# A change to a kernel

A Trainium2 kernel in raw Bass. Each change is traced through the code before it is run; then its result is given, and at the end why.

## The inputs

The reference program's inputs, by name, type and shape:

~~~text
L0_attn_hidden_states: float32 [8, 256, 256]
L0_attn_Wi: float32 [256, 256]
L0_attn_Wf: float32 [256, 256]
L0_attn_Wg: float32 [256, 256]
L0_attn_g_norm_weight: float32 [256]
L0_attn_Wo: float32 [256, 256]
L0_ffn_gate_w: float32 [8, 256]
L0_ffn_router_bias: float32 [8]
L0_ffn_W1: float32 [8, 256, 176]
L0_ffn_W3: float32 [8, 256, 176]
L0_ffn_W2: float32 [8, 176, 256]
L0_ffn_sw1: float32 [352, 256]
L0_ffn_sw3: float32 [352, 256]
L0_ffn_sw2: float32 [256, 352]
L1_attn_Wq: float32 [256, 256]
L1_attn_bq: float32 [256]
L1_attn_Wk: float32 [256, 256]
L1_attn_bk: float32 [256]
L1_attn_Wv: float32 [256, 256]
L1_attn_bv: float32 [256]
L1_attn_Wo: float32 [256, 256]
L1_attn_bo: float32 [256]
L1_ffn_gate_w: float32 [256, 16]
L1_ffn_expert_bias: float32 [16]
L1_ffn_shared_gate_w: float32 [256, 128]
L1_ffn_shared_up_w: float32 [256, 128]
L1_ffn_shared_down_w: float32 [128, 256]
L1_ffn_experts_gate_up: float32 [16, 256, 256]
L1_ffn_experts_down: float32 [16, 128, 256]
~~~

## The kernel

This version passes the check below. Parts that the changes do not touch are left out, as marked.

~~~python
import numpy as np
import concourse.bass as bass
from concourse import mybir
from contextlib import ExitStack
F32 = mybir.dt.float32
F16 = mybir.dt.float16
I32 = mybir.dt.int32
U32 = mybir.dt.uint32
ALU = mybir.AluOpType
ACT = mybir.ActivationFunctionType
# ... lines 11 to 16 stand in the diff
ROW = D + LINE
TOKEN, OWNER = D, D + 1
R = 8
SPACE = 2048 + P
B, S = 8, 256
BT = S // P
T = B * S
NTT = T // P
GT = 4
NG = NTT // GT
GW = GT * P
EPS = 1e-5
HEADS = 4
HD = D // HEADS
SCORE_SCALE = 0.5
BIG = 1.0e30
def turns(tiles, q):
    return len(range(q, tiles, R))
def rows_due(m, j, q):
    return turns(j + 1, q) + sum(1 for i in range(q, j + 1, R) if i >= m.FULL)
def list_chunks(m):
    full = [(0, 0, m.FIRST, 0)] if m.FIRST else []
    full += [(0, i, min(LINE, m.FULL - i), i) for i in range(m.FIRST, m.FULL, LINE)]
    return full + [(1, 0, m.E, m.FULL)]
def pair_turned(m, a):
    first = a + (m.TURNED if a == m.FULL else m.PLACES)
    return range(first, min(a + 2 + m.PLACES, m.TILES))
class Moe:
    def __init__(self, experts, hidden, shared, first=0, turned=2, lag=1, out_lag=2, places=2):
        self.E, self.H, self.SH = experts, hidden, shared
        self.TURNED, self.LAG, self.OUT_LAG, self.PLACES = turned, lag, out_lag, places
        assert out_lag >= 2 * lag and out_lag % 2 == 0 and turned <= places
        self.FIRST = first
# ... lines 50 to 58 stand in the diff
MAXE = 16
Q = 32
def macaron_kernel(nc, a, out):
    ctx = ExitStack()
    with ctx:
        def sb(name, shape, dt=F32):
            return ctx.enter_context(nc.sbuf_tensor(name, shape, dt))
        def sem(name):
            return ctx.enter_context(nc.semaphore(name))
# ... lines 68 to 71 left out
        ident = sb("ident", [P, P])
# ... lines 73 to 80 left out
        spare = sb("spare", [P, MOE1.TILES])
# ... lines 82 to 85 left out
        w13_at = sb("w13", [P, KD * MOE1.E * 2 * MOE1.H])
        w2_at = sb("w2", [P, MOE1.E * D])
        LAYERS = {}
        for n, m in (("f0", MOE0), ("f1", MOE1)):
            w2 = w2_at[:, :].rearrange("p (k e d) -> p k e d", k=len(m.KH), e=m.E)
            LAYERS[n] = dict(
                m=m,
# ... lines 93 to 99 stand in the diff
            )
        hw = {n: sb("h_" + n, [P, KD, D]) for n in ("wf", "wi", "wg", "wo")}
        hnorm = sb("h_norm", [P, KD])
        aw = {n: sb("a_" + n, [P, KD, D]) for n in ("wq", "wk", "wv", "wo")}
        abq = sb("a_bq", [P, KD])
        abk = sb("a_bk", [P, KD])
# ... lines 106 to 117 left out
        class Carve:
            def __init__(self):
                self.at = 0
            def __call__(self, *shape, dt=F32, parts=P):
                size = 1
                for s in shape:
                    size *= s
                cols = -(-size * (2 if dt == F16 else 4) // 4)
                ap = arena[0:parts, self.at:self.at + cols]
                self.at += -(-cols // LINE) * LINE
                assert self.at <= ARENA, self.at
                if dt != F32:
                    ap = ap.bitcast(dt)
                if len(shape) == 1:
                    return ap
                names = "abcd"[:len(shape)]
                return ap.rearrange(f"p ({' '.join(names)}) -> p {' '.join(names)}",
                                    **{n: s for n, s in zip(names[1:], shape[1:])})
# ... lines 136 to 165 left out
        f_diag = c(3, HALF)
        f_spread = c(2, HALF)
# ... lines 168 to 171 left out
        f_dest = c(4)
        f_eid = c(2, 48, dt=I32)
        f_start = c(3, 48, dt=I32)
        f_moved = c(2, MAXE)
        f_list1 = c(2)
        f_diag1 = c(2, 8)
# ... lines 178 to 191 stand in the diff
        xsT += [c(KD, P) for _ in range(2)]
        sg += [c(MOE1.H) for _ in range(2)]
# ... lines 194 to 199 stand in the diff
        g_si = [c(GW) for _ in range(KD)]
        g_t1 = [c(GW) for _ in range(KD)]
        g_o = [c(GW) for _ in range(KD)]
        g_so = [c(GW) for _ in range(KD)]
        g_sq = c(2, KD, GW)
        g_gw = [c(GW) for _ in range(KD)]
# ... lines 206 to 208 left out
        g_t = c(2, KD, GW)
        c = Carve()
        c.at = tiles_at
# ... lines 212 to 221 left out
        bank = [ctx.enter_context(nc.psum_tensor(f"bank{i}", [P, 512], F32)) for i in range(8)]
        x_rows = nc.dram_tensor("slot_rows", (MAXE * SPACE, ROW), F32, kind="Internal").ap()
        y_slots = nc.dram_tensor("result_slots", (MOE1.TILES * P, D), F32, kind="Internal").ap()
        y_rows = {n: nc.dram_tensor(n + "_result_rows", (2 * T + L["m"].TILES * P, D), F32, kind="Internal").ap()
                  for n, L in LAYERS.items()}
        x_in = [sem(f"x_in{g}") for g in range(NG)]
        loads = {}
        order = [("const", [(ident, a["ident"]), (ones, a["ones"]), (ones16, a["ones16"]),
                            (before16, a["before16"]), (iota, a["iota"]),
                            (tokens16, a["tokens16"]), (spare, a["spare"])])]
        for n in ("f0", "h", "f1", "a"):
            if n in LAYERS:
                L = LAYERS[n]
                order.append((n + "_router", [(L["router"][:, :, 0:L["m"].E], a[n + "_router"]), (L["bias"], a[n + "_bias"])]))
                order.append((n + "_shared", [(L["s1"], a[n + "_s1"]), (L["s3"], a[n + "_s3"]), (L["s2"], a[n + "_s2"])]))
# ... lines 237 to 243 stand in the diff
                order.append(("h", [(hw[k], a["h_" + k]) for k in hw] + [(hnorm, a["h_norm"])]))
            else:
                order.append(("a", [(aw[k], a["a_" + k]) for k in aw]
                              + [(abq, a["a_bq"]), (abk, a["a_bk"]), (abv, a["a_bv"]), (abo, a["a_bo"])]))
        for name, parts in order:
            loads[name] = (sem("in_" + name), 16 * len(parts))
        def load_now(eng, name):
            for dst, src in dict(order)[name]:
                full = dst[tuple(slice(None) for _ in dst.shape)]
# ... lines 253 to 266 left out
        def count(name, total):
            if name not in made:
                made[name], left_at[name] = sem(name), 0
            got = Count(made[name], left_at[name])
# ... lines 271 to 275 left out
        UNITS = [(0, 2), (2, 4), (4, 6), (6, 8), (8, 12), (12, 16)]
        def stage(number, kind, prev):
# ... lines 278 to 286 left out
            lists = {}
            if mixes:
                m = LAYERS[kind]["m"]
                nk, tiles = len(m.KS), m.TILES
                totals |= dict(combined1=NTT, slotted=NG, rl_psum=NG, rl_copied=NG, lg_psum=NG, scored=NG,
                               route=ROUTE_STEPS + 3 * (tiles // 4) + (FIRST_STEPS if m.FIRST else 0), both=NG, carried=NG, pos_psum=NG, listed=1, list_psum=1, experts=1, starts=1,
                               up=NG * nk, silu=NG * nk, hid=NG * nk, down=NTT, shared_added=NTT)
                if prev is None:
                    totals |= dict(ends=1, filled=16 * m.E)
                totals |= dict(dest=tiles // 4)
                totals |= {k: tiles for k in ("r_xT_psum", "r_xT", "r_up", "r_silu", "r_hid", "r_hT_psum",
                                              "r_hT", "r_down", "r_y")}
                if m.FIRST:
# ... lines 300 to 305 stand in the diff
                totals |= dict(ms_psum=NG, ms_rows=NG, ms_back=NG, ms=NG, rms=NG, o_psum=NTT)
            else:
                totals |= dict(q_psum=B, q=B * KD, k_psum=B, k=B * KD, v_psum=B, v=B, s_psum=B * KD,
                               f_psum=B * KD, fT=B * KD, o_psum=B, bo=B, exp=B * 2 * HEADS, pm=B * 2 * HEADS)
                totals |= {k: B * HEADS for k in ("mx", "nm", "ri", "pT_psum")}
                totals |= dict(pT0=B * KD, pT1=B * KD)
            got = {k: count(k, n) for k, n in totals.items()}
            got |= {k: [count(f"{k}{q}", n) for q, n in enumerate(each)] for k, each in lists.items()}
            got |= dict(kind=kind, prev=prev, mixes=mixes, nd=nd, x_new=count(f"x_new{number % 2}", NTT))
            return got
        stages, prev = [], None
        kinds = ["f0", "h", "f0", "f1", "a", "f1"]
        for number, kind in enumerate(kinds):
# ... lines 319 to 342 left out
        def down_bank(s, g, half):
            held = g - HELD[s["kind"]]
            if s["kind"] == "f1":
                return bank[((2, 4), (6, 7), (6, 7), (4, 5))[g][half]]
            return bank[(6, 7)[half] if held < 0 or held % 2 == 0 else (4, 5)[half]]
        def gate_bank(g, k, c):
            return bank[2 + (3 * KD * g + KD * k + c) % 4]
        def beside_choice(g):
# ... lines 351 to 356 stand in the diff
            return bank[6][:, 0:2 * LAYERS[s["kind"]]["m"].FIRST]
        def known(j):
            return isinstance(j, int)
        def after(j, n):
            return not known(j) or j >= n
        def sequences(body):
# ... lines 363 to 368 left out
        def _(sp):
            x_dram = a["x"].rearrange("(g t p) d -> g p t d", g=NG, p=P)
            def load_x(g):
                sp.dma_start(X[:, g * GT:(g + 1) * GT, :], x_dram[g]).then_inc(x_in[g], 16)
            load_x(0)
            load_now(sp, "const")
            sp.wait_ge(zeros_set, 1)
            load_x(1)
            sp.wait_ge(routers_set, len(LAYERS))
# ... lines 378 to 382 left out
            sp.wait_ge(*loads["f0_shared"])
            for name in ("h", "f1_router", "f1_shared", "a"):
                load_now(sp, name)
            for n, s in enumerate(stages):
                if not s["mixes"]:
                    continue
                tiles = LAYERS[s["kind"]]["m"].TILES
                E = LAYERS[s["kind"]]["m"].E
                if s["prev"] is None:
                    sp.wait_ge(*s["ends"](1))
                    _, ends = nc.values_load_multi_w_load_instructions(
                        f_end[0:1, 0:E], engines=(mybir.EngineType.SP,), min_val=0, max_val=E * SPACE - P,
                        skip_runtime_bounds_check_because="an expert has at most as many rows as there are tokens")
                    for e in range(E):
                        sp.dma_start(x_rows[bass.ds(ends[e], P), :], zeros[:, :]).then_inc(s["filled"].sem, 16)
                m = LAYERS[s["kind"]]["m"]
                rows = [{}, {}, {}]
                def starts(which, first, n, at):
                    _, got = nc.values_load_multi_w_load_instructions(
                        f_start[0:1, which, first:first + n], engines=(mybir.EngineType.SP,), min_val=0,
                        max_val=E * SPACE - P,
                        skip_runtime_bounds_check_because="the vector engine has limited them to the regions")
                    for k in range(n):
                        rows[which][first + k] = got[k]
                def load_rows(j):
                    q = j % R
                    if m.FIRST and j == m.FIRST:
                        sp.wait_ge(*s["starts"](1))
                    for chunk in list_chunks(m):
                        if chunk[3] == j:
                            starts(*chunk)
                    if j == 0:
                        if s["prev"] is None:
                            sp.wait_ge(*s["filled"](16 * E))
                        sp.wait_ge(*s["rows_out"][0](16 * 2 * GT * (NG - 1)))
                    if m.FIRST and j == m.FULL:
                        starts(2, 0, E, 0)
# ... lines 420 to 426 stand in the diff
                        sp.dma_start(xs[:, q, :], x_rows[bass.ds(rows[0][j], P), :]).then_inc(s["row_in"][q].sem, 16)
                    else:
                        e = j - m.FULL
                        kept = x_rows[bass.ds(rows[2][e], HALF), :] if m.FIRST else x_rows[e * SPACE:e * SPACE + HALF, :]
# ... lines 431 to 439 stand in the diff
                second = y_rows[s["kind"]][T:2 * T, :].rearrange("(u t p) d -> u p t d", t=2, p=P)
                for u in range(2 * NG):
                    sp.dma_start(XN[:, 2 * u:2 * u + 2, 0:D], first[u]).then_inc(s["y_in"][u].sem, 16)
                    sp.dma_start(Y2[:, 2 * u:2 * u + 2, :], second[u]).then_inc(s["y_in"][u].sem, 16)
                if s["prev"] is None:
                    for e in range(MAXE):
                        sp.dma_start(x_rows[e * SPACE:(e + 1) * SPACE, :].rearrange("(t p) d -> p t d", p=P),
                                     zeros[:, :].unsqueeze(1).broadcast_to((P, SPACE // P, ROW))
                                     ).then_inc(regions_zero[e // MOE0.E], 16)
                if s["kind"] == "f0" and stages[n + 1]["kind"] == "f1":
                    load_now(sp, "f1_experts")
            last = stages[-1]
            out_t = out.rearrange("(u t p) d -> u p t d", t=2, p=P)
            for u in range(2 * NG):
                sp.wait_ge(*last["x_new"](2 * (u + 1)))
                sp.dma_start(out_t[u], X[:, 2 * u:2 * u + 2, :]).then_inc(out_stored, 16)
            sp.wait_ge(out_stored, 16 * 2 * NG)
        @block.gpsimd
        def _(pool):
# ... lines 459 to 465 left out
            def in_turn(s, g, t):
                if early(s) and g == 0:
                    pool.wait_ge(*s["prev"]["s_psum"](12 + t))
                elif s["kind"] == "f0":
# ... lines 470 to 473 left out
                    elif g == 3 and t == 2:
                        pool.wait_ge(*s["down"](GT))
# ... lines 476 to 480 left out
            for n, s in enumerate(stages):
                if not s["mixes"]:
                    continue
                tiles = LAYERS[s["kind"]]["m"].TILES
# ... lines 485 to 494 left out
                for j in range(tiles):
                    if j % 4 == 0:
                        pool.wait_ge(*s["dest"](j // 4 + 1))
                    pool.wait_ge(*s["r_y"](j + 1))
# ... lines 499 to 508 left out
        def _(act):
# ... lines 510 to 520 left out
            def unit_stdev(s, n):
                first, end = UNITS[n]
                act.wait_ge(*s["aggr"](n + 1))
                act.activation(sd[:, first:end], mv[:, first:end, 1], ACT.Sqrt, bias=epsc[:, :]).then_inc(s["stdev"].sem, 1)
# ... lines 525 to 529 left out
            def copy_pair(s, g, h, b):
                act.wait_ge(*s["xT_psum"](2 * g + h + 1))
                at = (GT * g + 2 * h) * P
                act.activation(XT[:, :, at:at + 2 * P], bank[b][:, :].rearrange("p (k n) -> p k n", k=KD),
                               ACT.Copy).then_inc(s["xT"].sem, 1)
# ... lines 535 to 537 left out
            def logits(s, g):
                act.wait_ge(*s["rl_psum"](g + 1))
                act.activation(lgT, logits_bank(s, g)[:, 0:P], ACT.Copy).then_inc(s["rl_copied"].sem, 1)
# ... lines 541 to 546 left out
            def mixture(s):
                L = LAYERS[s["kind"]]
                m = L["m"]
                nk = len(m.KS)
                def shared_silu(n):
                    kp = m.KS[n % nk]
# ... lines 553 to 555 left out
                    act.activation(f_sg[n % 2][0:kp, :], bank[2 + n % 2][0:kp, :], ACT.Silu).then_inc(s["silu"].sem, 1)
# ... lines 557 to 583 left out
                def xT(j):
                    act.wait_ge(*s["r_xT_psum"](j + 1))
                    if j >= places:
                        act.wait_ge(*s["r_up"](j - places + 1))
                    act.activation(xsT[j % places], of_tile(0, j, D).rearrange("p (k n) -> p k n", k=KD),
                                   ACT.Copy).then_inc(s["r_xT"].sem, 1)
                def silu(j):
                    act.wait_ge(*s["r_up"](j + 1))
                    if j >= places:
                        act.wait_ge(*s["r_hid"](j - places + 1))
                    act.activation(sg[j % places][:, 0:m.H], of_tile(2, j, m.H), ACT.Silu).then_inc(s["r_silu"].sem, 1)
                def y(j):
                    q, r = j % R, j // R
                    act.wait_ge(*s["r_down"](j + 1))
                    if j >= R:
                        act.wait_ge(*s["y_out"][q](16 * r))
                    act.activation(ys[q], of_tile(6, j, D), ACT.Copy).then_inc(s["r_y"].sem, 1)
                def full_tile(j):
                    silu(j)
                    xT(j + m.TURNED)
                    if j >= m.OUT_LAG:
                        y(j - m.OUT_LAG)
                def split_pair(a):
                    b = a + 1
                    silu(a)
                    silu(b)
                    y(a - m.OUT_LAG)
# ... lines 611 to 622 stand in the diff
                    shared_silu(n)
            def recurrence(s):
                def forget(g):
                    for c in range(KD):
                        n = KD * g + c
                        act.wait_ge(*s["f_psum"](n + 1))
# ... lines 629 to 632 left out
                def squares(g):
# ... lines 634 to 636 left out
                    act.activation(g_rows, bank[1][:, 0:P], ACT.Copy).then_inc(s["ms_rows"].sem, 1)
# ... lines 638 to 641 left out
                def gate(g, c):
# ... lines 643 to 649 left out
                    act.activation(g_gw[c], gate_bank(g, 2, c)[:, :], ACT.Copy, scale=hnorm[:, c:c + 1]).then_inc(s["gw"].sem, 1)
# ... lines 651 to 685 left out
            def attention(s):
# ... lines 687 to 707 left out
                def copy_pT(b, c):
# ... lines 709 to 711 left out
                    act.activation(pT[0], bank[4][:, :].rearrange("p (k n) -> p k n", k=2),
                                   ACT.Copy).then_inc(s["pT0"].sem, 1)
                def features(b, c, side):
                    act.wait_ge(*s["f_psum"](KD * b + c + 1))
                    act.activation(fT[:, side, c, :], bank[6][:, c * S:(c + 1) * S], ACT.Copy).then_inc(s["fT"].sem, 1)
# ... lines 717 to 769 left out
        def _(pe):
# ... lines 771 to 781 left out
            def transpose_pairs(s, g, banks):
                for h in range(2):
                    if g:
                        pe.wait_ge(*s["xT"](2 * (g - 1) + h + 1))
                    transpose_pair(s, g, h, banks[h])
            def logits(s, g):
                L = LAYERS[s["kind"]]
                pe.wait_ge(*s["xT"](2 * (g + 1)))
# ... lines 790 to 798 left out
            def logits_back(s, g):
# ... lines 800 to 804 left out
                pe.transpose(scores_bank(s, g)[:, 0:P], lgT, ident[:, :]).then_inc(s["lg_psum"].sem, 1)
# ... lines 806 to 817 left out
            def mixture(s):
                L = LAYERS[s["kind"]]
                m = L["m"]
                E, nk = m.E, len(m.KS)
                def shared_up(n):
                    g, c = n // nk, n % nk
                    kp = m.KS[c]
# ... lines 825 to 831 left out
                def shared_down(g):
# ... lines 833 to 836 left out
                    for h in range(2):
# ... lines 838 to 841 left out
                        for t in (2 * h, 2 * h + 1):
# ... lines 843 to 846 left out
                            last.then_inc(s["down"].sem, 1)
# ... lines 848 to 855 left out
                def first_lists():
                    pe.wait_ge(*s["first_listed"](1))
                    pe.matmul(first_bank(s), ones[:, :], f_diag1[:, :, 0:m.FIRST].rearrange("p c j -> p (c j)"),
                              start=True, stop=True, skip_group_check=True).then_inc(s["first_psum"].sem, 1)
# ... lines 860 to 887 left out
                if nk > 1:
# ... lines 889 to 893 left out
                    pe.wait_ge(*s["experts"](1))
# ... lines 895 to 901 left out
                def xT(j):
                    q = j % R
                    pe.wait_ge(*s["row_in"][q](16 * rows_due(m, j, q)))
                    if j >= 2:
                        pe.wait_ge(*s["r_xT"](j - 1))
                    for k in range(KD):
                        last = pe.transpose(of_tile(0, j, D)[:, k * P:(k + 1) * P], xs[:, q, k * P:(k + 1) * P], ident[:, :])
                    last.then_inc(s["r_xT_psum"].sem, 1)
                chosen = [{}, {}]
                def experts(which, first, n, at):
                    _, got = nc.values_load_multi_w_load_instructions(
                        f_eid[0:1, which, first:first + n], engines=(mybir.EngineType.PE,), min_val=0, max_val=E - 1,
                        skip_runtime_bounds_check_because="the vector engine has limited them to the experts")
                    for k in range(n):
                        chosen[which][first + k] = got[k]
                def whose(j):
                    if j < m.FULL:
                        return [(slice(0, P), bass.ds(chosen[0][j], 1))]
                    e = j - m.FULL
                    return [(slice(0, HALF), bass.ds(chosen[1][e], 1)), (slice(HALF, P), slice(e, e + 1))]
                def up(j):
                    pe.wait_ge(*s["r_xT"](j + 1))
                    if j >= 2:
                        pe.wait_ge(*s["r_hid"](j - 1))
# ... lines 926 to 931 left out
                    last.then_inc(s["r_up"].sem, 1)
                def hid(j):
                    pe.wait_ge(*s["r_hid"](j + 1))
                    if j >= 2:
                        pe.wait_ge(*s["r_hT"](j - 1))
# ... lines 937 to 939 left out
                    last.then_inc(s["r_hT_psum"].sem, 1)
                def down(j):
                    pe.wait_ge(*s["r_hT"](j + 1))
                    if j >= 2:
                        pe.wait_ge(*s["r_y"](j - 1))
                    elif j == 1 and m.FIRST:
                        pe.wait_ge(*s["experts"](1))
                    for k, kp in enumerate(m.KH):
                        for lanes, e in whose(j):
                            last = pe.matmul(of_tile(6, j, D)[lanes], hT[j % places][0:kp, k, lanes],
                                             L["w2"][k][:, e, :], start=(k == 0), stop=(k == len(m.KH) - 1))
                    last.then_inc(s["r_down"].sem, 1)
                def full_tile(j):
                    up(j)
                    if m.FIRST and j == 1:
                        tile_lists()
                    for chunk in list_chunks(m):
                        if chunk[3] and chunk[3] == j + 3:
                            if chunk[3] == m.FIRST:
                                pe.wait_ge(*s["experts"](1))
                            experts(*chunk)
                    xT(j + m.TURNED)
                    if j >= m.LAG:
                        hid(j - m.LAG)
                    if j >= m.OUT_LAG:
                        down(j - m.OUT_LAG)
                def split_pair(a):
                    b = a + 1
                    early_hid = range(a - m.LAG, a) if a == m.FULL else ()
                    late = m.LAG > 1
                    up(a)
                    up(b)
                    if not late:
                        for j in early_hid:
                            hid(j)
                    down(a - m.OUT_LAG)
                    if a > m.FULL or late:
                        down(b - m.OUT_LAG)
                    for j in pair_turned(m, a):
                        xT(j)
                    if late:
                        hid(a - m.LAG)
                        hid(b - m.LAG)
                    else:
                        if a == m.FULL:
# ... lines 985 to 1006 stand in the diff
                for g in range(HELD[s["kind"]], NG):
                    shared_down(g)
            def recurrence(s):
                loaded(pe, "h")
                released = [s["in_"], s["in_"], s["si"], s["si"], s["gw"], s["gw"]]
                def product(g, k, c):
# ... lines 1013 to 1021 left out
                def next_pair(g, h):
                    pe.wait_ge(*s["xT"](2 * g + h))
                    transpose_pair(s, g, h, 0)
                def project(g):
                    pe.wait_ge(*s["xT"](2 * (g + 1)))
# ... lines 1027 to 1051 left out
                def squares_back(g):
                    pe.wait_ge(*s["ms_rows"](g + 1))
                    pe.transpose(bank[1][:, P:2 * P], g_rows, ident[:, :]).then_inc(s["ms_back"].sem, 1)
# ... lines 1055 to 1075 left out
            def attention(s):
# ... lines 1077 to 1084 left out
                def queries(b):
                    pe.wait_ge(*s["xT"](b + 1))
# ... lines 1087 to 1089 left out
                def keys(b):
                    pe.wait_ge(*s["q"](KD * (b + 1)))
                    g, at = ripe(b - 1, 1)
                    if at == 3 and 0 <= g < EARLY:
                        pe.wait_ge(*follows["xT"](2 * (g + 1)))
                    project(b, "wk", s["k_psum"])
                def values(b, side):
                    pe.wait_ge(*s["xT"](b + 1))
# ... lines 1098 to 1154 left out
                def step(b, side):
                    for c in range(KD):
# ... lines 1157 to 1166 left out
                        if b in TRANSPOSED_AT:
                            pe.wait_ge(*s["xT"](2 * TRANSPOSED_AT[b] + c))
# ... lines 1169 to 1178 left out
                        if at == 2 and 0 <= g <= EARLY:
                            if g:
                                placed(follows, g)
                            else:
                                pe.wait_ge(*s["xT"](2 * NG))
# ... lines 1184 to 1210 left out
        def _(dve):
            def constants():
# ... lines 1213 to 1217 left out
                dve.tensor_scalar(upper[:, :], tokens[:, 0:1], float(HALF), None, ALU.is_gt).then_inc(numbers_set, 1)
                dve.tensor_scalar(past_first[:, :], region[:, :], float(HALF), None, ALU.add).then_inc(numbers_set, 1)
# ... lines 1220 to 1223 left out
            def shared_add(s, g):
                for h in range(2):
                    dve.wait_ge(*s["down"](GT * g + 2 * (h + 1)))
# ... lines 1227 to 1264 left out
            def unit(s, n):
                first, end = UNITS[n]
# ... lines 1267 to 1294 left out
            def routing(s):
                L = LAYERS[s["kind"]]
# ... lines 1297 to 1335 left out
                                          ALU.add).then_inc(s["both"].sem, 1)
# ... lines 1337 to 1378 left out
                def tile_lists():
# ... lines 1380 to 1407 left out
                    dve.tensor_tensor(f_diag, ident[:, 0:HALF].unsqueeze(1).broadcast_to((P, 3, HALF)),
                                      f_list[:, :].unsqueeze(2).broadcast_to((P, 3, HALF)), ALU.mult).then_inc(s["listed"].sem, 1)
                lists = lists_bank(s)[:, 0:3 * HALF].rearrange("p (c j) -> p c j", c=3)
                spans = ((0, m.FULL), (2 * m.FULL, 2 * m.FULL + E))
                left = (m.FIRST, 0)
                def copy_lists():
# ... lines 1414 to 1423 left out
                    last.then_inc(s["experts"].sem, 1)
                fixed, split = f_fixed[:, :, 0:E], f_lane[:, :, m.FULL:NT]
                def limits():
                    (_, full), (at, end) = spans
                    dve.wait_ge(*s["experts"](1))
# ... lines 1429 to 1433 left out
                def lanes():
# ... lines 1435 to 1438 left out
                def dest(b):
                    js, qs = slice(4 * b, 4 * (b + 1)), slice(4 * (b % 2), 4 * (b % 2 + 1))
                    dve.wait_ge(*s["r_xT_psum"](4 * (b + 1)))
                    chain(dve.tensor_tensor(f_mine, xs[:, qs, OWNER], f_lane[:, 0, js], ALU.is_equal))
                    chain(dve.scalar_tensor_tensor(f_dest, f_mine, float(-T), xs[:, qs, TOKEN], ALU.mult, ALU.add))
                    chain(dve.tensor_tensor(f_dest, f_dest, f_lane[:, 1, js], ALU.mult))
                    dve.scalar_tensor_tensor(f_rows[:, js], f_dest, -1.0, f_off[:, js], ALU.add, ALU.add).then_inc(s["dest"].sem, 1)
                    dve.wait_ge(*s["dest"](b + 1))
# ... lines 1447 to 1460 left out
                def shared_hidden(first, end):
                    for n in range(first, end):
                        g, c = n // nk, n % nk
                        kp = m.KS[c]
                        dve.wait_ge(*s["silu"](n + 1))
                        if n >= HTS:
                            dve.wait_ge(*s["down"](GT * ((n - HTS) // nk + 1)))
# ... lines 1468 to 1473 left out
            def mixture(s):
                L = LAYERS[s["kind"]]
# ... lines 1476 to 1479 left out
                weights, lanes, dest, shared_hidden = (r[k] for k in ("weights", "lanes", "dest", "shared_hidden"))
# ... lines 1481 to 1540 left out
                def hid(j):
                    dve.wait_ge(*s["r_silu"](j + 1))
                    if j >= places:
                        dve.wait_ge(*s["r_hT_psum"](j - places + 1))
                    dve.tensor_tensor(hh[j % places][:, 0:m.H], sg[j % places][:, 0:m.H], of_tile(2, j, 2 * m.H)[:, m.H:2 * m.H],
                                      ALU.mult).then_inc(s["r_hid"].sem, 1)
                def hidT(j):
                    dve.wait_ge(*s["r_hT_psum"](j + 1))
                    if j >= places:
                        dve.wait_ge(*s["r_down"](j - places + 1))
                    for k, kp in enumerate(m.KH):
                        last = dve.tensor_copy(hT[j % places][0:kp, k, :], of_tile(4, j, 2 * P)[0:kp, k * P:(k + 1) * P])
                    last.then_inc(s["r_hT"].sem, 1)
                def full_tile(j):
                    if j >= m.LAG:
                        hidT(j - m.LAG)
                    hid(j)
                    if nk == 1 and j == 1:
                        copy_lists()
                        limits()
                    if nk == 1 and j == 2:
                        lanes()
                        dest(0)
                    elif j % 4 == 1 and (j > 1 or nk > 1):
                        dest(j // 4)
                def split_pair(a):
                    b = a + 1
                    hid(a)
                    if m.LAG == 1:
                        if a == m.FULL:
                            hidT(a - 1)
                        hid(b)
                        hidT(a)
                        hidT(b)
                    else:
                        hid(b)
                        hidT(a - m.LAG)
# ... lines 1578 to 1587 stand in the diff
                weights()
                shared_hidden(HELD_UP[nk], NG * nk)
                if s["kind"] == "f1":
                    for g in range(HELD["f1"], NG if s["next"] is None else NG - 1):
                        shared_add(s, g)
                elif s["next"]["kind"] != "h":
                    for g in range(HELD["f0"], NG - 1):
                        shared_add(s, g)
                assert steps[0] == ROUTE_STEPS + 3 * (NT // 4) + (FIRST_STEPS if m.FIRST else 0), (steps, m.E)
# ... lines 1597 to 1644 left out
            def attention(s):
# ... lines 1646 to 1648 left out
                def values(b, side):
# ... lines 1650 to 1652 left out
                    dve.tensor_tensor(vv[:, side], bank[7][:, :].rearrange("p (t d) -> p t d", t=BT),
                                      abv[:, :].unsqueeze(1).broadcast_to((P, BT, D)), ALU.add).then_inc(s["v"].sem, 1)
# ... lines 1655 to 1662 left out
                def copy_pT(b, c):
# ... lines 1664 to 1666 left out
                    dve.tensor_copy(pT[1], bank[5][:, :].rearrange("p (k n) -> p k n", k=2)).then_inc(s["pT1"].sem, 1)
# ... lines 1668 to 1676 left out
                def add_out(b):
                    dve.wait_ge(*s["o_psum"](b + 1))
                    dve.wait_ge(*s["bo"](b + 1))
                    for t in range(BT):
                        x = X[:, BT * b + t, :]
                        dve.tensor_tensor(x, bank[7][:, t * D:(t + 1) * D], x, ALU.add).then_inc(s["x_new"].sem, 1)
# ... lines 1683 to 1724 left out
                def arrive(n):
                    first, end = UNITS[n]
                    dve.wait_ge(*s["prev"]["shared_added"](GT * (first // GT + 1)))
                    combine_pair(s["prev"], n)
                    dve.wait_ge(*s["prev"]["x_new"](end))
# ... lines 1730 to 1764 left out
def kernel(**inputs):
# ... lines 1766 to 1770 left out
    def rows(w):
# ... lines 1772 to 1777 left out
    f0, f1, h, at = "L0_ffn_", "L1_ffn_", "L0_attn_", "L1_attn_"
# ... lines 1779 to 1808 left out
~~~

## The check

Each version is built for the chip and then run in the instruction-level simulator with its race detector on. The run must end, and the outputs must be finite and agree with the reference within bounds. A version can fail by a data race, a semaphore race, a deadlock, NaN or inf, wrong values, a read of memory that it has not written, or a refusal by the build. The simulator fills memory that was never written with NaN and refuses most reads of bytes that still belong to an earlier tile. The race detector takes semaphore waits and drains, with what follows from them, as order. Queue order serves between TensorE's matmuls and transposes, except in the row-tile case below; on another engine it does not order a compute instruction's write after an earlier compute instruction's read, whatever the distance. It also counts as data races, when nothing orders them, two engines on one PSUM bank and 32-partition quadrant, reads included; two matmuls from different row tiles of one tiling mode into one bank and quadrant; and two Pool instructions in which different Q7 cores both read or both write the same 16 partitions, the cores being counted from each operand's start partition. A wait on an engine's compute instruction covers its earlier compute instructions. Most reads of SBUF or PSUM bytes last written under another tensor's name are refused, padding included.

## Change 1, to the kernel above

~~~diff
--- before.py
+++ after.py
@@ -11,6 +11,7 @@
 AX = mybir.AxisListType
 P = 128
 HALF = P // 2
+HALVES = (slice(0, HALF), slice(HALF, P))
 D = 256
 KD = D // P
 LINE = 16
@@ -50,9 +51,10 @@
         assert first * P <= 2 * GW * (NG - 1) - experts * (P - 1)
         self.FULL = -(-((2 * T - 1) // HALF - experts) // 2)
         self.TILES = self.FULL + experts
-        parts = -(-hidden // P)
-        assert hidden % parts == 0
-        self.KH = [hidden // parts] * parts
+        self.KH = [min(P, hidden - k) for k in range(0, hidden, P)]
+        self.REST = hidden - P
+        self.PAIRED = self.REST > 0
+        assert self.REST <= HALF and self.FULL % 2 == 0 and experts % 2 == 0
         self.KS = [min(P, shared - k) for k in range(0, shared, P)]
 MOE0 = Moe(8, 176, 352)
 MOE1 = Moe(16, 128, 128, first=8, turned=3, lag=2, out_lag=4, places=4)
@@ -93,7 +95,7 @@
                 router=sb(n + "_router", [P, KD, Q]),
                 bias=sb(n + "_bias", [P, m.E]),
                 w13=w13_at[:, 0:KD * m.E * 2 * m.H].rearrange("p (k e h) -> p k e h", k=KD, e=m.E),
-                w2=[w2[0:kp, k] for k, kp in enumerate(m.KH)],
+                w2=[w2[:, k] for k in range(len(m.KH))],
                 s1=sb(n + "_s1", [P, KD, m.SH]),
                 s3=sb(n + "_s3", [P, KD, m.SH]),
                 s2=sb(n + "_s2", [P, len(m.KS), D]),
@@ -178,14 +180,18 @@
         f_end = c(MAXE, dt=I32)
         tiles_at = c.at
         xs = c(R, ROW)
+        turned_at = c.at
         xsT = [c(KD, P) for _ in range(2)]
         sg = [c(176) for _ in range(2)]
+        inner_at = c.at
         hh = [c(176) for _ in range(2)]
         hT = [c(2, P) for _ in range(2)]
+        inner_end = c.at
         ys = [c(D) for _ in range(R)]
         f_rows = c(48, dt=I32)
         f_sg = [c(GW) for _ in range(2)]
         HTS = 9
+        shared_at = c.at
         f_HT = c(HTS, GW)
         end_at = c.at
         c.at -= (HTS - NG) * GW
@@ -194,6 +200,19 @@
         hh += [c(MOE1.H) for _ in range(2)]
         hT += [c(1, P) for _ in range(2)]
         assert c.at <= end_at
+        FREE, FREE_END = 2, 6
+        RESTS = 3
+        c = Carve()
+        c.at = turned_at
+        p_xT = [c(2 * KD, P)]
+        c.at = inner_at
+        p_hT = [c(3, P) for _ in range(2)]
+        assert c.at <= inner_end
+        c.at = shared_at + FREE * GW
+        p_xT += [c(2 * KD, P)]
+        p_h = c(2, 3 * P)
+        p_rest = c(RESTS, D)
+        assert c.at <= shared_at + FREE_END * GW
         c = Carve()
         g_keep = [c(GW) for _ in range(KD)]
         g_in = [c(GW) for _ in range(KD)]
@@ -237,7 +256,8 @@
                 k0 = 0
                 w2 = []
                 for k, kp in enumerate(L["m"].KH):
-                    w2.append((L["w2"][k], a[n + "_w2"][k0:k0 + kp]))
+                    for at in (0, HALF) if k else (0,):
+                        w2.append((L["w2"][k][at:at + kp], a[n + "_w2"][k0:k0 + kp]))
                     k0 += kp
                 order.append((n + "_experts", [(L["w13"], a[n + "_w13"])] + w2))
             elif n == "h":
@@ -300,6 +320,8 @@
                     totals |= dict(first_listed=1, first_psum=1, first_starts=1, first_experts=1)
                 lists = dict(rows_out=[16 * 2 * GT * (NG - 1), 16 * 2 * GT], row_in=[16 * rows_due(m, tiles - 1, q) for q in range(R)], y_out=[16 * turns(tiles, q) for q in range(R)],
                              y_in=[32] * (2 * NG))
+                if m.PAIRED:
+                    lists |= dict(rest_in=[16 * len(range(q, tiles // 2, RESTS)) for q in range(RESTS)])
             elif kind == "h":
                 totals |= {k: KD * NG for k in ("f_psum", "i_psum", "g_psum", "keep", "in_", "si", "sq", "t1",
                                                 "scan", "gw", "so", "t")}
@@ -351,6 +373,10 @@
             return range(max(g - 2, 0), max(g - 1, 0))
         def of_tile(first, j, width):
             return bank[first + j % 2][:, 0:width]
+        def turned_half(p, r):
+            return bank[r][:, p % 2 * D:(p % 2 + 1) * D].rearrange("p (c n) -> p c n", n=HALF)
+        def inner_half(p, r):
+            return bank[4 + r][:, p % 2 * 3 * HALF:(p % 2 + 1) * 3 * HALF].rearrange("p (c n) -> p c n", n=HALF)
         def lists_bank(s):
             return bank[7]
         def first_bank(s):
@@ -420,7 +446,7 @@
                     if j == m.FIRST:
                         sp.wait_ge(*s["rows_out"][1](16 * 2 * GT))
                     if j >= R:
-                        sp.wait_ge(*s["r_xT_psum"](j - R + 1))
+                        sp.wait_ge(*s["r_xT_psum"](j - R + (2 - j % 2 if m.PAIRED else 1)))
                         if j % 4 == 0:
                             sp.wait_ge(*s["dest"]((j - R) // 4 + 1))
                     if j < m.FULL:
@@ -431,9 +457,30 @@
                         sp.dma_start(xs[HALF:P, q, :], kept).then_inc(s["row_in"][q].sem, 16)
                         sp.dma_start(xs[0:HALF, q, :], x_rows[bass.ds(rows[1][e], HALF), :]
                                      ).then_inc(s["row_in"][q].sem, 16)
+                def load_rest(p):
+                    j, q = 2 * p + 1, p % RESTS
+                    if p == 0:
+                        sp.wait_ge(*s["experts"](1))
+                        sp.wait_ge(*s["down"](2 * GT))
+                    if p >= RESTS:
+                        sp.wait_ge(*s["r_down"](2 * (p - RESTS + 1)))
+                    which, at = (0, j) if j < m.FULL else (1, j - m.FULL)
+                    _, got = nc.values_load_multi_w_load_instructions(
+                        f_eid[0:1, which, at:at + 1], engines=(mybir.EngineType.SP,), min_val=0, max_val=E - 1,
+                        skip_runtime_bounds_check_because="the vector engine has limited them to the experts")
+                    sp.dma_start(p_rest[HALF:HALF + m.REST, q, :].unsqueeze(1),
+                                 a[s["kind"] + "_w2"][P:m.H, bass.ds(got[0], 1), :]).then_inc(s["rest_in"][q].sem, 16)
                 sp.wait_ge(*s["first_starts" if m.FIRST else "starts"](1))
                 for j in range(tiles):
                     load_rows(j)
+                    if m.PAIRED and j == R - 1:
+                        for p in range(RESTS):
+                            load_rest(p)
+                    elif m.PAIRED and j > R and j % 2:
+                        load_rest(j // 2 - 4)
+                if m.PAIRED:
+                    for p in range(tiles // 2 - 4, tiles // 2):
+                        load_rest(p)
                 for q in range(R):
                     sp.wait_ge(*s["y_out"][q](16 * turns(tiles, q)))
                 first = y_rows[s["kind"]][0:T, :].rearrange("(u t p) d -> u p t d", t=2, p=P)
@@ -611,12 +658,32 @@
                     for j in pair_turned(m, a):
                         xT(j)
                     y(b - m.OUT_LAG)
-                for j in range(m.TURNED):
-                    xT(j)
-                for j in range(m.FULL):
-                    full_tile(j)
-                for a in range(m.FULL, m.TILES, 2):
-                    split_pair(a)
+                def turn_pair(p):
+                    act.wait_ge(*s["r_xT_psum"](2 * (p + 1)))
+                    if p >= 2:
+                        act.wait_ge(*s["r_up"](2 * (p - 1)))
+                    for r, rows in enumerate(HALVES):
+                        act.activation(p_xT[p % 2][:, :, rows], turned_half(p, r), ACT.Copy).then_inc(s["r_xT"].sem, 1)
+                def pair(p):
+                    silu(2 * p)
+                    silu(2 * p + 1)
+                    if p >= 1:
+                        y(2 * p - 2)
+                        y(2 * p - 1)
+                    if p + 2 < m.TILES // 2:
+                        turn_pair(p + 2)
+                if m.PAIRED:
+                    turn_pair(0)
+                    turn_pair(1)
+                    for p in range(m.TILES // 2):
+                        pair(p)
+                else:
+                    for j in range(m.TURNED):
+                        xT(j)
+                    for j in range(m.FULL):
+                        full_tile(j)
+                    for a in range(m.FULL, m.TILES, 2):
+                        split_pair(a)
                 for j in range(m.TILES - m.OUT_LAG, m.TILES):
                     y(j)
                 for n in range(HELD_UP[nk], NG * nk):
@@ -985,22 +1052,89 @@
                             down(b - m.OUT_LAG)
                         hid(a)
                         hid(b)
+                def turn_pair(p):
+                    for j in (2 * p, 2 * p + 1):
+                        pe.wait_ge(*s["row_in"][j % R](16 * rows_due(m, j, j % R)))
+                    if p >= 2:
+                        pe.wait_ge(*s["r_xT"](2 * (p - 1)))
+                    for i in range(2):
+                        for k in range(KD):
+                            for r, rows in enumerate(HALVES):
+                                last = pe.transpose(turned_half(p, r)[:, 2 * i + k, :],
+                                                    xs[rows, (2 * p + i) % R, k * P:(k + 1) * P], ident[rows, rows])
+                    last.then_inc(s["r_xT_psum"].sem, 2)
+                def up_pair(p):
+                    pe.wait_ge(*s["r_xT"](2 * (p + 1)))
+                    for i, j in enumerate((2 * p, 2 * p + 1)):
+                        if p >= 1:
+                            pe.wait_ge(*s["r_hid"](j - 1))
+                        for k in range(KD):
+                            for lanes, e in whose(j):
+                                last = pe.matmul(of_tile(2, j, 2 * m.H)[lanes], p_xT[p % 2][:, 2 * i + k, lanes],
+                                                 L["w13"][:, k, e, :], start=(k == 0), stop=(k == KD - 1))
+                        last.then_inc(s["r_up"].sem, 1)
+                def hid_pair(p):
+                    pe.wait_ge(*s["r_hid"](2 * (p + 1)))
+                    if p >= 2:
+                        pe.wait_ge(*s["r_hT"](2 * (p - 1)))
+                    for c in range(3):
+                        for r, rows in enumerate(HALVES):
+                            last = pe.transpose(inner_half(p, r)[:, c, :], p_h[rows, p % 2, c * P:(c + 1) * P], ident[rows, rows])
+                    last.then_inc(s["r_hT_psum"].sem, 2)
+                def down_pair(p):
+                    pe.wait_ge(*s["r_hT"](2 * (p + 1)))
+                    for j, c in ((2 * p, 0), (2 * p + 1, 2)):
+                        if p >= 1:
+                            pe.wait_ge(*s["r_y"](j - 1))
+                        for lanes, e in whose(j):
+                            pe.matmul(of_tile(6, j, D)[lanes], p_hT[p % 2][:, c, lanes], L["w2"][0][:, e, :],
+                                      start=True, stop=False, skip_group_check=True)
+                def rest_pair(p):
+                    q = p % RESTS
+                    pe.wait_ge(*s["rest_in"][q](16 * (p // RESTS + 1)))
+                    for i, j in enumerate((2 * p, 2 * p + 1)):
+                        part = slice(HALF * i, HALF * i + m.REST)
+                        for n, (lanes, e) in enumerate(whose(j)):
+                            w = p_rest[part, q, :] if i and n == 0 else L["w2"][1][part, e, :]
+                            last = pe.matmul(of_tile(6, j, D)[lanes], p_hT[p % 2][part, 1, lanes], w,
+                                             start=False, stop=True, skip_group_check=True)
+                        last.then_inc(s["r_down"].sem, 1)
+                def pair(p):
+                    up_pair(p)
+                    for chunk in list_chunks(m):
+                        if chunk[3] and chunk[3] == 2 * p + 4:
+                            experts(*chunk)
+                    if p >= 1:
+                        down_pair(p - 1)
+                        rest_pair(p - 1)
+                    if p + 2 < m.TILES // 2:
+                        turn_pair(p + 2)
+                    hid_pair(p)
                 loaded(pe, s["kind"] + "_experts")
                 pe.wait_ge(*s["first_experts" if m.FIRST else "experts"](1))
                 experts(*list_chunks(m)[0])
-                for j in range(m.TURNED):
-                    xT(j)
-                for j in range(m.FULL):
-                    full_tile(j)
-                for a in range(m.FULL, m.TILES, 2):
-                    split_pair(a)
+                if m.PAIRED:
+                    turn_pair(0)
+                    turn_pair(1)
+                    for p in range(m.TILES // 2):
+                        pair(p)
+                    down_pair(m.TILES // 2 - 1)
+                    rest_pair(m.TILES // 2 - 1)
+                else:
+                    for j in range(m.TURNED):
+                        xT(j)
+                    for j in range(m.FULL):
+                        full_tile(j)
+                    for a in range(m.FULL, m.TILES, 2):
+                        split_pair(a)
                 if m.LAG > 1:
                     down(m.TILES - 4)
                     down(m.TILES - 3)
                     hid(m.TILES - 2)
                     hid(m.TILES - 1)
-                down(m.TILES - 2)
-                down(m.TILES - 1)
+                if not m.PAIRED:
+                    down(m.TILES - 2)
+                    down(m.TILES - 1)
                 for n in range(HELD_UP[nk], NG * nk):
                     shared_up(n)
                 pe.wait_ge(*s["r_y"](m.TILES))
@@ -1578,10 +1712,32 @@
                         hidT(b - m.LAG)
                     if b % 4 == 1 and b + 2 < NT:
                         dest(b // 4)
-                for j in range(m.FULL):
-                    full_tile(j)
-                for a in range(m.FULL, m.TILES, 2):
-                    split_pair(a)
+                def pair(p):
+                    if p >= 2:
+                        dve.wait_ge(*s["r_hT_psum"](2 * (p - 1)))
+                    for j, pieces in ((2 * p, ((0, 0, m.H),)), (2 * p + 1, ((P + HALF, P, m.H), (2 * P, 0, P)))):
+                        dve.wait_ge(*s["r_silu"](j + 1))
+                        for at, first, end in pieces:
+                            last = dve.tensor_tensor(p_h[:, p % 2, at:at + end - first], sg[j % 2][:, first:end],
+                                                     of_tile(2, j, 2 * m.H)[:, m.H + first:m.H + end], ALU.mult)
+                        last.then_inc(s["r_hid"].sem, 1)
+                    dve.wait_ge(*s["r_hT_psum"](2 * (p + 1)))
+                    if p >= 2:
+                        dve.wait_ge(*s["r_down"](2 * (p - 1)))
+                    for r, rows in enumerate(HALVES):
+                        dve.tensor_copy(p_hT[p % 2][:, :, rows], inner_half(p, r)).then_inc(s["r_hT"].sem, 1)
+                    if p % 2 == 0:
+                        dest(p // 2)
+                if m.PAIRED:
+                    between = p_h[:, :, P:2 * P].rearrange("p b (i n) -> p b i n", i=2)[:, :, :, m.REST:HALF]
+                    dve.memset(between, 0.0)
+                    for p in range(m.TILES // 2):
+                        pair(p)
+                else:
+                    for j in range(m.FULL):
+                        full_tile(j)
+                    for a in range(m.FULL, m.TILES, 2):
+                        split_pair(a)
                 if m.LAG > 1:
                     hidT(m.TILES - 2)
                     hidT(m.TILES - 1)
~~~

### Trace

1. The diff, in order.
- Constants: `HALVES`. `Moe` gets `KH` by 128s, `REST`, `PAIRED` and an assert.
- `w2` views now span 128 partitions. The experts load gets one more copy of the second `w2` piece, at partition 64.
- Arena: `turned_at`, `inner_at`, `inner_end`, `shared_at`, then `p_xT`, `p_hT`, `p_h`, `p_rest`.
- Semaphores `rest_in0..2`.
- PSUM views: `turned_half` (banks 0, 1) and `inner_half` (banks 4, 5).
- SP: a new count for the wait in `load_rows`, plus `load_rest` and its schedule.
- ACT: `turn_pair` and `pair`.
- PE: `turn_pair`, `up_pair`, `hid_pair`, `down_pair`, `rest_pair` and `pair`.
- DVE: `pair` and a memset of gaps in `p_h`.

2. Shapes. For MOE0, (4095//64 − 8) = 55, so FULL = 28 and TILES = 36, giving 18 pairs. `KH` = [128, 48] and `REST` = 48. The assert holds: 48 ≤ 64, and 28 and 8 are even. For MOE1, FULL = 24, TILES = 40 and `REST` = 0, so it keeps the old path with `KH` = [128]. The `w2` pieces go to rows 0:128, then 0:48 and 64:112. `loads` takes 16 times the length of the list, so its target follows the added part.

3. Arena. `p_xT[0]` takes 4·128 = 512 columns, exactly the two `xsT` of 256. `p_hT` takes 768 of the 864 columns between `inner_at` and `inner_end`. From `shared_at` + 1024: `p_xT[1]` ends at 1536, `p_h` at 2304, `p_rest` at 3072 = 6·512. The assert is met with equality. No range overlaps another new one.

4. Are slots 2 to 5 of `f_HT` free by then? `load_rest(0)` waits on `s["down"](2 * GT)`. The values of `HELD` and `HELD_UP` are left out, so whether that count comes before the tiles cannot be read here. No finding rests on it.

5. Is every column of `p_h` written before PE reads it? Even tile: 0:176. Odd tile: 192:240 and 256:384. The gaps are 176:192 and 240:256, and `between` covers columns 48:64 of each 64 within 128:256, which is the same two ranges. `hid_pair` waits `r_hid`, incremented after the memset on DVE, and that wait covers it.

6. PSUM banks 0 and 1. `turned_half(p, r)` is `bank[r][:, p % 2 * D:(p % 2 + 1) * D]`. Pair 0 uses columns 0:256 of both banks; pair 1 uses columns 256:512 of the same two. The old `of_tile(0, j, D)` put successive tiles in different banks; now successive pairs share both. So what keeps ACT's copy of pair p away from PE's transposes of pair p+1?

7. First trips. PE runs `turn_pair(0)`: it waits for `row_in` of tiles 0 and 1, transposes into banks 0 and 1, and `last.then_inc(s["r_xT_psum"].sem, 2)`. It goes straight to `turn_pair(1)`, whose waits are `row_in[2]` and `row_in[3]`; `if p >= 2` skips the `r_xT` wait. ACT's `turn_pair(0)` passes `r_xT_psum(2)` and reads `turned_half(0, 0)`, bank 0, all 128 partitions. PE's pair 1 writes bank 0, columns 256:512, all 128 partitions. Rows 2 and 3 come from SP, which for j < 8 has no wait on `r_xT`. Nothing puts ACT's read before PE's write, or after it: ACT waits only for the count 2 that pair 0 gave. This is one bank and quadrant used by two engines without order. The Trainium skill's PSUM page states that disjoint columns of one bank still collide and that a guard must go by bank and quadrant.

8. Does a later wait repair this in the steady state? PE's `turn_pair(2)`, in `pair(0)`, waits `r_xT(2)`, and `up_pair(0)` before it also waits `r_xT(2)`. Each pair adds 2, so that covers pair 0 only. ACT's copy of pair 1 raises `r_xT` to 4, and PE waits for 4 only in `up_pair(1)`. `down_pair` and `rest_pair` are skipped at p = 0. So PE's pair 2 may write bank 0 while ACT reads pair 1 there. Middle trip p = 5: `turn_pair(7)` has `r_xT(12)`, while ACT's copy of pair 6 gives 14. `down_pair(4)` waits `r_y` up to 8, and ACT issues those y copies before `turn_pair(6)`. Still open. The last one, `turn_pair(17)` in `pair(15)`, has `r_xT(32)` against the needed 34: the same.

9. Banks 4 and 5, which have the same shape. `hid_pair(p)` waits `r_hid(2 * (p + 1))`. DVE makes those increments after its `p_hT` copies of pair p−1, in program order, and a wait on an engine's compute instruction covers its earlier compute instructions. So PE's write comes after DVE's read of those banks, and this one is closed.

10. Row tiles. Transposes from rows 0:64 go to bank 0 (or 4), those from 64:128 to bank 1 (or 5), so different row tiles do not share a bank in one pair. In `rest_pair`, even tiles use partitions 0:48 into bank 6 and odd tiles 64:112 into bank 7. Between `down_pair` (128 rows) and `rest_pair`, the Trainium skill's rule concerns row tiles of one tiling mode; no second fault is claimed.

11. The schedule of `load_rest`. At j = 7 it runs for p = 0, 1, 2. Then `elif m.PAIRED and j > R and j % 2` calls `load_rest(j // 2 - 4)`: j = 9 gives 0, j = 11 gives 1, j = 13 gives 2, j = 15 gives 3, j = 35 gives 13; the tail does 14 to 17. Pairs 0, 1 and 2 are loaded twice.

12. Consequence. `rest_in0` gets 7·16 = 112 against the listed 96. Before the second `load_rest(0)`, SP has waited `r_xT_psum(2)` and `dest(1)`; neither follows the first load's completion or PE's `rest_pair(0)`. So two DMAs write `p_rest[64:112, 0]` unordered, and the second may also overlap PE's read. `rest_pair(3)` waits `rest_in0` ≥ 32, which the duplicate already supplies: a semaphore race and possibly stale weights. All of this lies after the first turned pairs.

13. Row slots in `xs`: j = 8 waits `r_xT_psum(2)`, and j = 9 also 2. Both cover pair 0. `dest(b)` for b = 0..8 runs at p = 0, 2, .., 16, nine in all, equal to 36//4. No hang follows from these counts.

14. Weighing. The first fault met is in stage 0: ACT's copy of turned pair 0 out of banks 0 and 1 against PE's transposes of pair 1 into the same banks, with no wait on any schedule. The doubled `load_rest` comes later and adds DMA races plus a semaphore race. The forecast is a data race on a PSUM bank.

Verdict before the run: it fails with a data race (chance of passing: 3 in 100).

### Result

The version failed with a data race.

~~~text
PsumBankConflict: PSUM bank conflict (core 0): PE WRITE(bank0) and the earlier Activation READ(bank0) both use PSUM bank 0, partitions 0-31, and nothing orders them: the earlier instruction is Activation instruction #41 and engine PE is only synchronized with Activation instructions through #38.
Prior Instruction I-3406 : ACT Activation wait:S[r_xT_psum]>=2 out=[dt.float32@arena_set+5520:[[15008, 128], [128, 4], [1, 64]]] in=[dt.float32@bank0_set:[[512, 128], [1, 256]], 0, 1, 0] func=ActivationFunctionType.Copy  update:S[r_xT]++1
Current Instruction I-5590 :  PE Matmult wait:S[row_in3]>=16 out=[dt.float32@bank0_set+256:[[512, 128], [1, 64]]] in=[dt.float32@ident_set:[[128, 64], [1, 64]], dt.float32@arena_set+3888:[[15008, 64], [1, 128]]] start_tensor_calc=True stop_tensor_calc=True is_transpose=True tile_size=(64, 128) tile_position=(0, 0) 
~~~

## Trying a fix

Step 7 found this fault: I-3406 is ACT's `turn_pair(0)` reading bank 0 after `r_xT_psum` 2; I-5590, waiting `row_in3`, is PE's pair 1 writing columns 256 onward. PE is synchronized through #38, not #41. Step 12's doubled loads are mended too.

~~~diff
--- before.py
+++ after.py
@@ -478,7 +478,7 @@
                             load_rest(p)
                     elif m.PAIRED and j > R and j % 2:
-                        load_rest(j // 2 - 4)
+                        load_rest(j // 2 - 1)
                 if m.PAIRED:
-                    for p in range(tiles // 2 - 4, tiles // 2):
+                    for p in range(tiles // 2 - 1, tiles // 2):
                         load_rest(p)
                 for q in range(R):
@@ -1056,6 +1056,6 @@
                     for j in (2 * p, 2 * p + 1):
                         pe.wait_ge(*s["row_in"][j % R](16 * rows_due(m, j, j % R)))
-                    if p >= 2:
-                        pe.wait_ge(*s["r_xT"](2 * (p - 1)))
+                    if p >= 1:
+                        pe.wait_ge(*s["r_xT"](2 * p))
                     for i in range(2):
                         for k in range(KD):
~~~

`r_xT` at 2p covers both copies of pair p-1 before PE writes pair p; ACT issues them one round earlier, so no cycle appears. Loads run 0 to 2, 3 to 16, then 17: 96 counts per `rest_in`. `load_rest(p)` needs only pair p-3's down products, whose rows are already loaded. The remaining risk is the left-out `HELD` values behind `down(2 * GT)`, and row-tile rules in `rest_pair`. Chance of passing: 73 in 100.

The patched version passed the check.

The run confirms the patched version as a whole; no chip ran it. The new wait cures the bank fault. It gives up the overlap of PE's transposes with ACT's copy of the pair before, so the column halves in `turned_half` no longer buy any. The two changed `load_rest` lines make each pair load once, but no run tested them alone. The forecast rightly left `HELD` open as left out.

## Why change 1 failed

The rule that decides is the Trainium skill's PSUM page: guard by bank and quadrant, since disjoint columns still collide. The kernel before also waited two buffers back, with `r_xT(j - 1)` in `xT(j)`, but `of_tile(0, j, D)` alternates banks, so that wait covered the bank's last reader.

The doubled loads, which no run showed, break another rule: two DMAs that write the same bytes need a completion wait between them, and a count that a duplicate can fill does not prove that the wanted load has landed.

By the same page, accesses that overlap on a chip raise `PSUM_COLLISION`, and colliding reads mostly return wrong data. A chip was not run.

The trace in hindsight. The forecast was right. Step 7 decided it, and step 8 carried it to later pairs. One phrase in step 8 is false: "PE waits for 4 only in `up_pair(1)`". `turn_pair(3)` also waits `r_xT(4)`, though later in `pair(1)`, so the finding stands. Steps 11 and 12 recount correctly. The failing run stopped before it could show that second fault, and the patched version removes it with `j // 2 - 1` and a tail of one load. Step 4 rested on left-out lines and claimed nothing.

To carry over. When a change packs successive PSUM buffers into column halves of one bank, recount each reuse wait by bank and quadrant: a wait two buffers back that sufficed for alternating banks leaves the previous buffer's reader unguarded, unless another wait covers it.
